# Cross-attention with rotary position encoding, then a sixteen-expert mixture-of-experts layer

A Trainium2 kernel in raw Bass, and a series of changes to it. Each change is traced through the code, then its result is given.

The kernel runs attention over 64 batches as a software pipeline in which every engine walks the same steps r and handles batches at fixed offsets from r. Pool scatters the attention output rows, two copies per token, into per-expert regions of `slots`, as the routing computed on Vector directs. A second loop over NS slot tiles follows: SP feeds a tile into one of eight `xg` slots, PE transposes and multiplies it, Scalar and Vector apply the gated activation, and Pool scatters the result into `results`. SP then gathers the two results of each token into `pair_in`, and Vector adds them, weighted by `gate`, into `X`, which already holds the shared expert's product. Explicit semaphores order the engines, and most wait values in the loops are computed from the step number.

## The inputs

The reference program's inputs, by name, type and shape:

~~~text
x: float32 [64, 64, 256]
ctx_2048: float32 [64, 64, 256]
L0_xattn_Wq: float32 [64, 64]
L0_xattn_bq: float32 [64]
L0_xattn_Wk: float32 [64, 64]
L0_xattn_bk: float32 [64]
L0_xattn_Wv: float32 [64, 64]
L0_xattn_bv: float32 [64]
L0_xattn_Wo: float32 [64, 64]
L0_xattn_bo: float32 [64]
L0_ffn_Wr: float32 [16, 256]
L0_ffn_bias: float32 [16]
L0_ffn_Wg: float32 [16, 256, 128]
L0_ffn_Wu: float32 [16, 256, 128]
L0_ffn_Wd: float32 [16, 128, 256]
L0_ffn_sWg: float32 [256, 128]
L0_ffn_sWu: float32 [256, 128]
L0_ffn_sWd: float32 [128, 256]
~~~

## The kernel

This version passes the check below. Parts that the changes do not touch are left out, as marked.

~~~python
import itertools
from contextlib import ExitStack
import concourse.bass as bass
from concourse import mybir
ALU = mybir.AluOpType
ACT = mybir.ActivationFunctionType
AX = mybir.AxisListType
F32 = mybir.dt.float32
BF16 = mybir.dt.bfloat16
I32 = mybir.dt.int32
class Step:
    def __init__(self, r, i=None, turn=4):
        self.r, self.i, self.turn = r, i, turn
    def batch(self, off=0):
        return self.r + off if self.i is None else self.turn * self.i + (self.r + off)
    def pair(self, off=0):
        h = (self.r + off) // 2
        return h if self.i is None else self.turn // 2 * self.i + h
    def mod(self, n, off=0):
        return (self.r + off) % n
    def odd_pair(self, off=0):
        return (self.r + off) // 2 % 2
    def value(self, per_batch, add):
        v = per_batch * self.r + add
        return v if self.i is None else (self.turn * per_batch) * self.i + v
    def pairs(self, off, per=1, add=0):
        v = per * ((self.r + off) // 2) + add
        return v if self.i is None else (self.turn // 2 * per) * self.i + v
    def turns(self, off, n, per, add=0):
        v = per * ((self.r + off) // n) + add
        return v if self.i is None else (self.turn // n * per) * self.i + v
    def has(self, off, n=64):
        return self.i is not None or 0 <= self.r + off < n
def wait(eng, sem, value, most=None):
    if isinstance(value, int):
        if most is not None:
            value = min(value, most)
        if value <= 0:
            return
    eng.wait_ge(sem, value)
def xattn_moe(nc, x, ctx_in, w6, bias6, rope, ident_in, w_router, b_router, w_gu, w_down,
              shared_gu, shared_down, counts, below, out):
    NB, C, T = 64, 64, 256
    P = 128
    H, D = 8, 8
    ORDER = (0, 2, 4, 6, 1, 3, 5, 7)
    NP = NB // 2
    PARTS = 3
    KR = PARTS * PARTS * D
    MROW = 96
    SCALE = float(D) ** -0.5
    EPS = 1e-5
    E, I = 16, 128
    TT = NP
    NS = 80
    ROW = T + 4
    BIG = 1024.0
    REGION = 4224
    BLANK = E * REGION
    RING = 12
    GROUP = 4
    SIZES = (4,) * 7 + (2, 2)
    GROUPS = len(SIZES)
    W = GROUP * E
    NC = GROUPS * E
    def first_of(g):
        return sum(SIZES[:g])
    def ranked(g, ops):
        return 1 + sum(16 + n for n in SIZES[:g]) + ops
    def placed(g, k):
        return ranked(g, 12 + SIZES[g] + 2 * k + 2)
    EARLY = 28
    SPOTS = ((64, 3), (64, 5), (64, 7), (65, 3), (65, 6), (66, 3), (68, 1), (68, 4), (68, 6), (69, 1), (69, 4),
             (69, 6), (70, 0), (70, 2), (70, 4), (70, 6), *((71, k) for k in range(8)), *((72, k) for k in range(7)))
    def slots_for(g):
        return (2 * P * first_of(g + 1) + E * (P - 1)) // P
    LATE_COPY = 28
    PLACED = [(8 * g + 17, 6) for g in range(6)] + [(61, 6), (66, 1), (69, 2)]
    slots = nc.dram_tensor("slots", (BLANK + P, ROW), F32, kind="Internal").ap()
    results = nc.dram_tensor("results", (2 * TT * P, T), F32, kind="Internal").ap()
    SLOTS = PARTS + 2 * PARTS - 1
    scratch = nc.dram_tensor("parts", (NB, SLOTS, C, T), BF16, kind="Internal").ap()
    with ExitStack() as stack:
        def sb(name, shape, dt=F32):
            return stack.enter_context(nc.sbuf_tensor(name, shape, dt))
        def psum(name):
            return stack.enter_context(nc.psum_tensor(name, [P, 512], F32))
        def sem(name):
            return stack.enter_context(nc.semaphore(name))
        X = sb("X", [P, NP, T])
# ... lines 91 to 109 left out
        QK = sb("QK", [P, 8, H, T], BF16)
        Q = [QK[:, i] for i in range(4)]
        K = [QK[:, 4 + i] for i in range(4)]
        M = sb("M", [P, 2, 2 * H])
# ... lines 114 to 116 left out
        V = [wide[:, 1024 * i:1024 * i + 1024].rearrange("p (s b h e) -> p s b h e", s=2, b=2, h=H) for i in range(2)]
        Pr = [sb(f"Pr{i}", [P, 2 * T]) for i in range(H)]
        Vcols = [wide[:, 1024 * i:1024 * i + 1024] for i in range(2)]
        O = sb("O", [P, T])
        rden = sb("rden", [P, 16])
        On = [sb(f"On{i}", [P, 2, P]) for i in range(2)]
        OT = sb("OT", [P, T])
# ... lines 124 to 127 left out
        ring = sb("ring", [P, RING, ROW])
        xT_all = sb("xT_all", [P, TT, 2, P])
        xTs = [xn[:, i].rearrange("p (c n) -> p c n", c=2) for i in range(2)]
        blank = sb("blank", [P, ROW])[:]
        wr = sb("wr", [P, 2, E])
        wgu = QK[:].bitcast(F32).rearrange("p a h t -> p (a h t)").rearrange("p (e c i) -> p e c i", e=E, c=2)
        wd = sb("wd", [P, E, T])
        late = parts_sb[:].bitcast(F32)
        sgu = late[:, 0:512].rearrange("p (c i) -> p c i", c=2)
        sd = late[:, 512:768]
        cnt = sb("cnt", [P, E + TT + NS + E * E])
        low = sb("low", [P, 2, P])
        br = sb("br", [P, E])
        LG = sb("LG", [P, TT * E])
        route_sb = sb("route_sb", [P, 6, W])
        CU = sb("CU", [P, GROUPS + 1, W])
        GE, PA, PB, OH0, OH1, MM = [route_sb[:, i] for i in range(6)]
        ix = sb("ix", [P, 2, GROUP])[:]
        m1 = sb("m1", [P, 2, TT])[:]
        slot = sb("slot", [P, 2, TT], I32)
        small = sb("small", [P, 3, E])
        base, fill_at, ones = small[:, 0], small[:, 1].bitcast(I32), small[:, 2, 0:1]
        total, n_new, le, use = [sb(name, [P, NC]) for name in ("total", "n_new", "le", "use")]
        n_i = sb("n_i", [P, NC], I32)
        n_f, end, at_row = [sb(name, [P, NC + E]) for name in ("n_f", "end", "at_row")]
        slope, taken_by = sb("slope", [P, 2, NC]), sb("taken_by", [P, 2, NC])
        tab_f = sb("tab_f", [P, 4])
        tile_no = sb("tile_no", [P, 2])
        table = sb("table", [1, 2, P], I32)
        owner, first_row = table[:, 0], table[:, 1]
        prob = On[0][:, 0, :].rearrange("p (k n) -> p k n", n=TT)
        gate = On[1][:, 1, 0:2 * TT].rearrange("p (k n) -> p k n", n=TT)
        Lm, Le = Pr[4], Pr[5]
        own_gu = [Pr[6 + i][:].rearrange("p (c i) -> p c i", c=2) for i in range(2)]
        ids_out = sb("ids_out", [P, 8], mybir.dt.int32)
        xg = wide[:].rearrange("p (a t) -> p a t", a=8)
        sg = work[:, 0:2].rearrange("p a b t -> p a (b t)")
        aT = [work[:, 2 + i].rearrange("p b t -> p (b t)") for i in range(2)]
# ... lines 166 to 175 left out
        S_BANK = (taken[:H], taken[H:])
        S_BACK = [[next(d for d in range(1, 9) if taken[H * m + k - d] == taken[H * m + k]) for k in range(H)]
# ... lines 178 to 253 left out
        s_sa = sem("s_sa")
        s_sd = sem("s_sd")
        s_sx = sem("s_sx")
        s_t = sem("s_t")
        s_te = sem("s_te")
        s_g = sem("s_g")
        s_si = sem("s_si")
        s_a = sem("s_a")
        s_d = sem("s_d")
        s_ye = sem("s_ye")
        s_comb = sem("s_comb")
        s_hs = sem("s_hs")
        s_second = sem("s_second")
        s_xg = [sem(f"s_xg{i}") for i in range(8)]
        s_put = [sem(f"s_put{i}") for i in range(8)]
        s_idc = sem("s_idc")
        s_y = [sem(f"s_y{i}") for i in range(3)]
        s_o = [sem(f"s_o{i}") for i in range(2)]
        FIRST, LAST = -8, 73
        DRAIN = 64
        LOOP = None
        def steps(eng, step, first=FIRST, loop=LOOP, last=LAST, turn=4):
            for b in range(first, loop[0] if loop else last):
                step(Step(b, None, turn))
            if not loop:
                return
            with eng.Fori(loop[0] // turn, loop[1] // turn) as i:
                for r in range(turn):
                    step(Step(r, i, turn))
            for b in range(loop[1], last):
                step(Step(b, None, turn))
        def implied(eng, at, sem_, value):
            if at.r < 16 or at.r >= NS:
                wait(eng, sem_, value)
        PAD = 64
        MINUS = -1.0058441162109375
        Qf, Kf = [q.bitcast(F32) for q in Q], [k.bitcast(F32) for k in K]
        def shared_tile(at, k):
            return SPOTS.index((at.r, k)) if (at.r, k) in SPOTS else -1
        def fill_rows(half, engine):
            _, rows = nc.values_load_multi_w_load_instructions(
                fill_at[0:1, E // 2 * half:E // 2 * (half + 1)], engines=[engine], min_val=0, max_val=BLANK - P,
                skip_runtime_bounds_check_because="a region's first row and a count of at most 4096")
            return rows
        def apart(eng):
            eng.wait_ge(s_w, 48)
        block = stack.enter_context(nc.Block())
        @block.sync
        def _(sp):
            def load_x(g):
                sp.dma_start(X[:, 4 * g:4 * g + 4, :],
                             x.rearrange("(n p) t -> p n t", p=P)[:, 4 * g:4 * g + 4, :]).then_inc(s_x[g], 16)
# ... lines 306 to 312 left out
            def alone(sem_, value):
                wait(sp, sem_, known(value))
            def known(index):
                if not isinstance(index, int):
                    sp.compute_val(index)
                return index
            def load(dst, sems, at, off, pair):
                p = at.odd_pair(off)
                sp.dma_start(dst[:, p:p + 1, :].rearrange("p a t -> p (a t)"),
                             ctx_in.rearrange("(n p) t -> n p t", p=P)[bass.ds(pair, 1), :, :]
                             .rearrange("n p t -> (n p) t")).then_inc(sems[p], 16)
            def weights(n):
                e = 4 * n
                if n == 0:
                    sp.dma_start(wr[:], w_router.rearrange("(c p) i -> p c i", p=P)).then_inc(s_wr, 16)
                    sp.dma_start(br[:], b_router).then_inc(s_wr, 16)
                if n == 1:
                    sp.dma_start(cnt[:], counts).then_inc(s_wr, 16)
                    sp.dma_start(low[:], below).then_inc(s_wr, 16)
                if n == 2:
                    sp.wait_ge(s_blank, 2)
                    sp.dma_start(slots[BLANK:BLANK + P, :], blank).then_inc(s_fill, 16)
                sp.dma_start(wd[:, e:e + 4, :], w_down[e:e + 4].rearrange("e p t -> p e t")).then_inc(s_wx, 16)
            def late_weights():
                for n in range(4):
                    sp.wait_ge(s_ptw[n], (32, 64)[n % 2] * NP // 2)
                sp.dma_start(sgu, shared_gu.rearrange("(c p) i -> p c i", p=P)).then_inc(s_late, 16)
                sp.dma_start(sd, shared_down).then_inc(s_late, 16)
            def expert_weights():
                sp.wait_ge(s_ST, H * NB)
                for e in range(0, E, 4):
                    for c in range(2):
                        sp.dma_start(wgu[:, e:e + 4, c, :],
                                     w_gu.rearrange("e (c p) i -> p e c i", p=P)[:, e:e + 4, c, :]).then_inc(s_gu, 16)
            def step(at):
# ... lines 348 to 352 left out
                if at.i is None and at.r == 60:
                    late_weights()
                if at.i is None and at.r == DRAIN:
                    expert_weights()
                if at.r % 2 == 0 and at.has(8):
# ... lines 358 to 367 left out
                if at.has(3):
                    batch = known(at.batch(3))
                    c = at.mod(4, 3)
                    q_written, k_written = known(at.turns(3, 4, 32, 32)), known(at.turns(3, 4, 64, 64))
                    used = known(at.value(8, 0))
                    alone(s_ptw[2 * at.odd_pair(3)], q_written)
                    alone(s_ptw[2 * at.odd_pair(3) + 1], k_written)
                    alone(s_ST, used)
                    src = scratch[bass.ds(batch, 1)].rearrange("a s c t -> (a s) (c t)")
                    for dst, slot, turn in ((Q[c], 0, 0), (K[c], PARTS, C * T)):
                        g = src[slot:slot + 1]
                        rows = [[H * T, PARTS * D], [turn, PARTS], [1, H * T]]
                        sp.dma_start(dst[0:KR].rearrange("r h t -> r (h t)"),
                                     bass.AP(tensor=g.tensor, offset=g.offset, ap=rows)).then_inc(s_stk[c], 16)
                if at.has(1):
                    alone(s_tme, at.value(1, 2))
                    c = at.mod(4, 1)
                    m = at.mod(2, 1)
                    sp.dma_start(Q[c][MROW:MROW + 2].rearrange("r h t -> r (h t)"), Mt[:, m, :]).then_inc(s_mr[m], 16)
                if at.has(5):
                    pair = known(at.pair(5))
                    alone(s_pt, at.value(1, 6))
                    n, qk_ = at.mod(4, 5), at.mod(2, 5)
                    dst = scratch.rearrange("(n b) s c t -> n b c s t", b=2)
                    for half in range(2):
# ... lines 393 to 401 left out
            def feed(at):
                if at.has(0, NS):
                    read = known(at.value(1, -7))
                    row = early[at.r] if at.i is None and at.r < 8 else nc.values_load(first_row[0:1, bass.ds(at.batch(), 1)], engines=[mybir.EngineType.SP],
                                         min_val=0, max_val=BLANK,
                                         skip_runtime_bounds_check_because="at most the blank tile's row by its minimum")
                    alone(s_idc, read)
                    sp.dma_start(xg[:, at.mod(8), :], slots[bass.ds(row, P), :]).then_inc(s_xg[at.mod(8)], 16)
            sp.wait_ge(s_owner, 1)
            _, early = nc.values_load_multi_w_load_instructions(
                first_row[0:1, 0:8], engines=[mybir.EngineType.SP], min_val=0, max_val=BLANK,
                skip_runtime_bounds_check_because="at most the blank tile's row by its minimum")
            sp.wait_ge(s_first, 16 * TT)
            sp.wait_ge(s_second, 16 * TT)
            sp.wait_ge(s_fill, 16 * (E + 1))
            sp.wait_ge(s_PV, 2 * NB)
            res = results[0:2 * TT * P].rearrange("(k g p n) t -> p g k n t", k=2, n=4, p=P)
            sp.wait_ge(s_sd, EARLY)
            put_rows = [0] * 8
            def gather(g):
                for i in range(8):
                    needed = (slots_for(g) - i + 7) // 8
                    if needed > put_rows[i]:
                        sp.wait_ge(s_put[i], 16 * needed)
                        put_rows[i] = needed
                if g >= 3:
                    sp.wait_ge(s_comb, first_of(g - 2))
                a = first_of(g) % 4
                for k in range(2):
                    sp.dma_start(pair_in[:, g % 3, k, 0:SIZES[g]],
                                 res[:, first_of(g) // 4, k, a:a + SIZES[g]]).then_inc(s_y[g % 3], 16)
            def put_out(g):
                first, end = first_of(g), first_of(g + 1)
                sp.wait_ge(s_comb, end)
                sp.dma_start(out.rearrange("(n p) t -> p n t", p=P)[:, first:end], X[:, first:end, :]).then_inc(s_o[g % 2], 16)
            for n in range(NS):
                if n >= 36 and n % 8 == 4:
                    gather(n // 8 - 4)
# ... lines 440 to 449 left out
            for i in range(2):
                sp.wait_ge(s_o[i], 16 * ((GROUPS - i + 1) // 2))
        @block.gpsimd
        def _(pool):
            pieces = [(w[:], 0.0)]
            for i in range(2):
                pieces += [(V[i][:, :, :, :, 0:8], 0.0), (V[i][:, :, :, :, 9:32], 0.0), (V[i][:, :, :, :, 8:9], 1.0)]
            for n, (piece, fill) in enumerate(pieces):
                wait(pool, s_zero, n)
                nc.gpsimd.memset(piece, fill).then_inc(s_zero, 1)
            pool.wait_ge(s_zero, len(pieces))
            nc.gpsimd.memset(blank, 0.0).then_inc(s_blank, 1)
            pool.wait_ge(s_blank, 1)
            nc.gpsimd.iota(blank[:, T:T + 1].bitcast(mybir.dt.int32), pattern=[[0, 1]], base=2 * TT * P,
                           channel_multiplier=1).then_inc(s_blank, 1)
            pool.wait_ge(s_blank, 2)
            nc.gpsimd.memset(ring[:, :, T + 1:ROW], 0.0).then_inc(s_id, 1)
            nc.gpsimd.iota(tile_no[:, 0:1].bitcast(I32), pattern=[[0, 1]], base=0,
                           channel_multiplier=1).then_inc(s_const, 1)
            numbered = [1]
            STORES = {}
            for g in range(5):
                for k in range(2):
                    STORES[8 * g + 19 + 4 * k] = [("number", g, k, 0, 0), ("store", g, k, 4 * g, 4 * g + 2)]
                    STORES[8 * g + 21 + 4 * k] = [("store", g, k, 4 * g + 2, 4 * g + 4)]
            STORES[59] = [("number", 5, 0, 0, 0), ("store", 5, 0, 20, 22)]
            STORES[60] = [("store", 5, 0, 22, 24)]
            STORES[62] = [("number", 5, 1, 0, 0), ("store", 5, 1, 20, 22)]
            STORES[63] = [("store", 5, 1, 22, 24), ("number", 6, 0, 0, 0), ("store", 6, 0, 24, 26)]
            STORES[64] = [("store", 6, 0, 26, 28)]
            STORES[65] = [("number", 7, 0, 0, 0), ("number", 7, 1, 0, 0), ("number", 6, 1, 0, 0), ("store", 6, 1, 24, 28)]
            STORES[67] = [("store", 7, 0, 28, 30), ("store", 7, 1, 28, 30)]
            def number(g, k):
                first = GROUP * g % RING
                if GROUP * g < LATE_COPY:
                    wait(pool, (s_second, s_first)[k], 16 * GROUP * (g - 2 if k == 0 else g + 1))
                else:
                    first = (first + GROUP * k) % RING
                    wait(pool, s_second, 16 * GROUP * (g - 2 + k))
                nc.gpsimd.iota(ring[:, first:first + GROUP, T:T + 1].bitcast(I32), pattern=[[1, GROUP], [0, 1]],
                               base=TT * P * k + GROUP * P * g, channel_multiplier=GROUP).then_inc(s_id, 1)
                numbered[0] += 1
                pool.wait_ge(s_id, numbered[0])
            def scatter(g, k, first, end):
                pool.wait_ge(s_rt, placed(g, k))
                if k == 1 and first >= LATE_COPY:
                    pool.wait_ge(s_xc, (end - LATE_COPY) // 2)
                for n in range(first, end):
                    row = (n + GROUP * k if n >= LATE_COPY else n) % RING
                    pool.indirect_dma_start(
                        out=slots, out_offset=bass.IndirectOffsetOnAxis(ap=slot[:, k, n:n + 1], axis=0),
                        in_=ring[:, row, :], in_offset=None).then_inc((s_first, s_second)[k], 16)
            def step(at):
                if at.r % 2 == 0 and at.has(-4):
                    p = at.odd_pair(-4)
                    y, t = vv[:, p, 3:4], newton[:, 0:1]
                    if at.pair(-4) % GROUP == 0:
                        wait(pool, s_second, 16 * (at.pair(-4) - RING + GROUP))
                    wait(pool, s_guess, at.pairs(-4, add=1))
                    nc.gpsimd.tensor_tensor(y, vv[:, p, 0:1], newton[:, 1:2], ALU.pow).then_inc(s_nw, 1)
                    wait(pool, s_nw, at.pairs(-4, 3, 1))
                    nc.gpsimd.tensor_tensor(t, mv2[:, p, 0:1], y, ALU.mult).then_inc(s_nw, 1)
                    wait(pool, s_nw, at.pairs(-4, 3, 2))
                    nc.gpsimd.tensor_tensor(vv[:, p, 0:1], newton[:, 2:3], t, ALU.subtract).then_inc(s_nw, 1)
                for what, g, k, first, end in STORES.get(at.r, ()):
                    if what == "number":
                        number(g, k)
                    else:
                        scatter(g, k, first, end)
                if at.has(6):
                    p, h = at.odd_pair(6), at.mod(2)
                    wait(pool, s_rope, at.value(1, 7))
                    wait(pool, s_pt, at.value(1, 5))
                    nc.gpsimd.tensor_tensor(qk[:, h], rc[:, h], rs[:, h], ALU.add).then_inc(s_qk, 1)
                    wait(pool, s_ptw[at.mod(4, 6)], at.turns(6, 4, 64 if h else 32))
                    nc.gpsimd.tensor_tensor(parts[:, p, h, 0, :], rc[:, h], rs[:, h], ALU.add).then_inc(s_p1, 1)
                    wait(pool, s_p1, at.value(1, 7))
                    nc.gpsimd.tensor_tensor(rest[:, h], qk[:, h], parts[:, p, h, 0, :], ALU.subtract).then_inc(s_r1, 1)
                    nc.gpsimd.tensor_tensor(parts[:, p, h, 1, :], qk[:, h], parts[:, p, h, 0, :],
                                            ALU.subtract).then_inc(s_p2, 1)
                if at.has(2):
                    c = at.mod(2)
                    wait(pool, s_red, at.value(8, 24))
                    wait(pool, s_TM, at.value(1, 1))
                    nc.gpsimd.tensor_tensor(Mb[:, c, 0, :], M[:, c, :], newton[:, 2:3].to_broadcast([P, 2 * H]),
                                            ALU.subtract).then_inc(s_hi, 1)
                    wait(pool, s_hi, at.value(1, 3))
                    nc.gpsimd.tensor_tensor(Mb[:, c, 1, :], M[:, c, :], Mb[:, c, 0, :],
                                            ALU.subtract).then_inc(s_msp, 1)
                if at.has(6):
                    p, h = at.odd_pair(6), at.mod(2)
                    wait(pool, s_p2, at.value(1, 7))
                    nc.gpsimd.tensor_tensor(parts[:, p, h, 2, :], rest[:, h], parts[:, p, h, 1, :],
                                            ALU.subtract).then_inc(s_pt, 1)
            steps(pool, step)
            for k in range(2):
                scatter(8, k, 30, 32)
            def put(at):
                if at.has(-2, NS):
                    wait(pool, s_ye, at.value(1, -1))
                    pool.indirect_dma_start(
                        out=results, out_offset=bass.IndirectOffsetOnAxis(
                            ap=ids_out[:, at.mod(8, -2):at.mod(8, -2) + 1], axis=0),
                        in_=ys[at.mod(8, -2)], in_offset=None,
                        bounds_check=2 * TT * P - 1, oob_is_err=False).then_inc(s_put[at.mod(8, -2)], 16)
            steps(pool, put, 0, None, NS + 2)
        @block.scalar
        def _(act):
            act.wait_ge(s_mv1, 4)
            nc.scalar.activation(std1[:, 0:4], mv1[:, 0:4, 1], ACT.Sqrt, bias=eps[:, 0:1]).then_inc(s_std1, 1)
            fills = []
            def shared_silu(n):
                wait(act, s_sa, n - 1)
                wait(act, s_sg, n + 1)
                nc.scalar.activation(sg[:, n % 2, 0:I], up_bank[n % 2][:, 0:I], ACT.Silu).then_inc(s_ssi, 1)
            def step(at):
# ... lines 566 to 573 left out
                for k in range(H):
# ... lines 575 to 600 left out
                    if k == 2 and at.has(1):
                        m = at.mod(2, 1)
                        wait(act, s_TM, at.value(1, 2))
                        wait(act, s_mr[m], at.turns(1, 2, 16))
                        nc.scalar.activation(Mt[:, m, :], bank_a[:].bitcast(BF16)[0:4 * H, 0:P], ACT.Copy).then_inc(s_tme, 1)
                    if k == 2 and at.has(-1):
# ... lines 607 to 623 left out
                    n = shared_tile(at, k)
                    if 0 <= n < EARLY:
                        shared_silu(n)
                    if (at.r, k) == (69, 7):
# ... lines 628 to 637 left out
            def own_weights(n):
                if n % 8 == 0:
                    experts.extend(nc.values_load_multi_w_load_instructions(
                        owner[0:1, n:n + 8], engines=[mybir.EngineType.Activation], min_val=0, max_val=E - 1,
                        skip_runtime_bounds_check_because="a sum of steps that return to 0, at most E - 1")[1])
                wait(act, s_g, n - 1)
                nc.scalar.activation(own_gu[n % 2], wgu[:, bass.ds(experts[n], 1), :, :].rearrange("p a c i -> p (a c) i"),
                                     ACT.Copy).then_inc(s_own, 1)
# ... lines 646 to 648 left out
            def tile(at, n, base):
                if at.has(0, n):
                    implied(act, at, s_g, at.value(1, base - 1))
                    wait(act, s_t, at.value(1, base + 1))
                    nc.scalar.activation(xTs[at.mod(2)][:], tile_bank[at.mod(2)][:, 0:2 * P]
                                         .rearrange("p (c n) -> p c n", c=2), ACT.Copy).then_inc(s_te, 1)
                if at.has(-1, n):
                    if at.i is None and at.r == 1:
                        act.wait_ge(s_sa, EARLY)
                    implied(act, at, s_a, at.value(1, base - 2))
                    wait(act, s_g, at.value(1, base))
# ... lines 660 to 663 left out
            steps(act, lambda at: tile(at, NS, 0), 0, None, NS + 1)
            act.wait_ge(s_a, NS)
            for n in range(EARLY, TT):
                shared_silu(n)
        @block.vector
        def _(dve):
# ... lines 670 to 674 left out
            def stats(first, end):
                for p in range(first, end + 1):
                    if p < end:
                        if p % 4 == 0 or p == first:
                            dve.wait_ge(s_x[p // 4], 16)
                        wait(dve, s_mv1, p - 1)
                        nc.vector.bn_stats(st1[:, p % 2, :], X[:, p, :]).then_inc(s_st1, 1)
                    if p > first:
                        dve.wait_ge(s_st1, p)
                        nc.vector.bn_aggr(mv1[:, p - 1, :], st1[:, (p - 1) % 2, :]).then_inc(s_mv1, 1)
            def scales(first, end):
                dve.wait_ge(s_std1, 1 if first == 0 else 2)
                nc.vector.reciprocal(rstd1[:, first:end], std1[:, first:end]).then_inc(s_rc1, 1)
                dve.wait_ge(s_rc1, 1 if first == 0 else 2)
                nc.vector.scalar_tensor_tensor(shift1[:, first:end], mv1[:, first:end, 0], -1.0,
                                               rstd1[:, first:end], ALU.mult, ALU.mult).then_inc(s_rstd1, 1)
# ... lines 691 to 697 left out
            def then(ins):
                done[0] += 1
                ins.then_inc(s_rt, 1)
                dve.wait_ge(s_rt, done[0])
            def by_expert(t):
                return t[:].rearrange("p (n e) -> p n e", e=E)
            def over_experts(v, n=TT):
                return v.rearrange("p (n o) -> p n o", o=1).to_broadcast([P, n, E])
            def numbers(size):
                return cnt[:, 0:E].rearrange("p (o e) -> p o e", o=1).to_broadcast([P, size, E])
            def by_group(v):
                return v.rearrange("p (g e) -> p g e", e=E)
            def in_groups(v):
                return v.rearrange("p (o e) -> p o e", o=1).to_broadcast([P, GROUPS, E])
            def constants():
                nc.vector.memset(ones, 1.0)
                nc.vector.memset(n_f[:, 0:E], 0.0)
                nc.vector.memset(end[:, 0:1], 0.0)
                nc.vector.memset(at_row[:, NC:NC + 1], float(BLANK))
                nc.vector.memset(by_group(slope[:, 0])[:, :, 0:E - 1], 1.0)
                nc.vector.memset(by_group(slope[:, 0])[:, :, E - 1:E], 1.0 - E)
                nc.vector.memset(CU[:, 0, 0:E], 0.0).then_inc(s_const, 1)
                nc.vector.tensor_scalar(base, cnt[:, 0:E], 1024.0, float(REGION), ALU.add, ALU.mult).then_inc(s_const, 1)
                dve.wait_ge(s_const, 3)
                nc.vector.tensor_copy(tile_no[:, 1:2], tile_no[:, 0:1].bitcast(I32))
                nc.vector.tensor_copy(CU[0:1, 0, 0:E], base[0:1]).then_inc(s_rt, 1)
# ... lines 724 to 762 left out
            DUE = {(60, 3): (6, range(0, 2)), (60, 5): (6, range(2, 4)), (60, 6): (6, range(4, 6)),
# ... lines 764 to 769 left out
            SPREAD = {(0, 6): (0,), (0, 7): (1,), (1, 0): (2,), (1, 1): (3,), (1, 6): (4,), (1, 7): (5,),
                      (2, 1): (6,), (2, 6): (7,), (2, 7): (8,), (3, 0): (9,), (3, 1): (10,), (3, 7): (11,),
                      (4, 1): (12,), (4, 6): (13,), (4, 7): (14,), (5, 0): (15,), (5, 7): (16, 17), (6, 0): (18, 19)}
            def due(at, k):
                if (at.r, k) in DUE:
                    return DUE[at.r, k]
                for g in range(6):
                    if (at.r - 12 - 8 * g, k) in SPREAD:
                        return g, SPREAD[at.r - 12 - 8 * g, k]
                return 0, ()
            def shared_products(n, first, end):
                if first <= n - 1 < end:
                    j = n - 1
                    wait(dve, s_sd, j - 1)
                    wait(dve, s_ssi, j + 1)
                    nc.vector.tensor_tensor(aT[j % 2][:, 0:P], sg[:, j % 2, 0:I], up_bank[j % 2][:, I:2 * I],
                                            ALU.mult).then_inc(s_sa, 1)
                if first <= n - 3 < end:
                    j = n - 3
                    wait(dve, s_sd, j + 1)
                    nc.vector.tensor_tensor(X[:, j, :], X[:, j, :], down_bank[j % 2][:, 0:T],
                                            ALU.add).then_inc(s_sx, 1)
# ... lines 792 to 829 left out
            TABLES = {(69, 5): (0, 1, 2, 3), (69, 7): (4, 5, 6), (70, 1): (7, 8, 9), (70, 3): (10, 11, 12)}
            rest_of_pairs = {-6: (4, 6), -5: (6, 14), -4: (14, 23), -3: (23, NP)}
            def step(at):
                for k in range(H):
# ... lines 834 to 893 left out
                    n = shared_tile(at, k)
                    shared_products(n, 0, EARLY)
                    g, ops = due(at, k)
                    for n in ops:
# ... lines 898 to 914 left out
            def product(at, n, base):
                if at.has(-1, n):
                    if at.i is None and at.r == 1:
                        dve.wait_ge(s_sd, EARLY)
                    implied(dve, at, s_d, at.value(1, base - 2))
                    wait(dve, s_si, at.value(1, base))
                    nc.vector.tensor_tensor(aT[at.mod(2, -1)][:, 0:P], sg[:, at.mod(2, -1), 0:I],
                                            up_bank[at.mod(2, -1)][:, I:2 * I], ALU.mult).then_inc(s_a, 1)
            def slot_products(at):
                product(at, NS, 0)
                if at.has(-1, NS):
                    wait(dve, s_put[at.mod(8, -1)], at.turns(-1, 8, 16))
                    nc.vector.tensor_copy(ids_out[:, at.mod(8, -1):at.mod(8, -1) + 1],
                                          xg[:, at.mod(8, -1), T:T + 1].bitcast(I32)).then_inc(s_idc, 1)
                if at.has(-2, NS):
                    wait(dve, s_d, at.value(1, -1))
                    implied(dve, at, s_put[at.mod(8, -4)], at.turns(-2, 8, 16))
                    nc.vector.tensor_copy(ys[at.mod(8, -2)], down_bank[at.mod(2)][:, 0:T]).then_inc(s_ye, 1)
            def gates(n):
                dve.wait_ge(s_ex, 3)
                if n == 0:
                    then(nc.vector.tensor_reduce(prob[:, 2, :], by_expert(Le), AX.X, ALU.add))
                if n == 1:
                    then(nc.vector.reciprocal(prob[:, 3, :], prob[:, 2, :]))
                if n == 2:
                    then(nc.vector.tensor_tensor(prob[:, 1, :], prob[:, 0, :], prob[:, 3, :], ALU.mult))
                if n == 3:
                    then(nc.vector.scalar_tensor_tensor(prob[:, 2, :], prob[:, 3, :], 1e-9, prob[:, 1, :], ALU.add, ALU.add))
                if n == 4:
                    then(nc.vector.reciprocal(prob[:, 0, :], prob[:, 2, :]))
                if n == 5:
                    nc.vector.tensor_tensor(gate[:, 0, :], prob[:, 3, :], prob[:, 0, :], ALU.mult)
                    then(nc.vector.tensor_tensor(gate[:, 1, :], prob[:, 1, :], prob[:, 0, :], ALU.mult))
            def combine(g, j):
                k, n = j // SIZES[g], j % SIZES[g]
                p = first_of(g) + n
                if j == 0:
                    dve.wait_ge(s_y[g % 3], 32 * (g // 3 + 1))
                    dve.wait_ge(s_sx, first_of(g + 1))
                if k == 1:
                    dve.wait_ge(s_hs, p + 1)
                nc.vector.scalar_tensor_tensor(X[:, p, :], pair_in[:, g % 3, k, n, :], gate[:, k, p:p + 1], X[:, p, :],
                                               ALU.mult, ALU.add).then_inc((s_hs, s_comb)[k], 1)
            def step_of_slots(at):
                slot_products(at)
                if 12 <= at.r < 18:
                    gates(at.r - 12)
                g, j = (at.r - 33) // 8, (at.r - 33) % 8
                if 0 <= g < 6:
                    combine(g, j)
                if at.r >= 81 and g == 6:
                    for j in range(2 * (at.r - 81), 2 * (at.r - 80)):
                        combine(g, j)
            steps(dve, step_of_slots, 0, None, NS + 2)
            dve.wait_ge(s_d, NS)
            for j in range(2, 8):
                combine(6, j)
            for n in range(EARLY + 1, TT + 3):
                shared_products(n, EARLY, TT)
            for g in range(7, GROUPS):
                for j in range(2 * SIZES[g]):
                    combine(g, j)
        @block.tensor
        def _(pe):
            pe.wait_ge(s_wd, 32)
# ... lines 980 to 982 left out
            def held(at, bank, main):
                for sem_, value, most in ((main,) if at.i is not None else (main, *readers(at, bank))):
                    wait(pe, sem_, value, most)
            def readers(at, bank):
                even = at.r % 2 == 0
                if bank is bank_a:
                    return ((s_tme, at.value(1, 1), NB), (s_On, at.value(1, -1), NB),
                            (s_Ve, at.pairs(0 if even else 1, add=1), NP))
                last, norm = (-4, -8) if even else (-3, -7)
                return ((s_rope, at.value(1, 6), NB), (s_BTe, at.pairs(last, add=1), NP),
                        (s_x2, at.pairs(-4 if even else -5, add=1), NP),
                        (s_xte, at.pairs(norm if even else -7, add=1), NP), (s_lge, at.pairs(norm, add=1), NP))
            def shared_matmuls(n, first, end):
# ... lines 996 to 1003 left out
                if first <= n - 2 < end:
# ... lines 1005 to 1007 left out
                    nc.tensor.matmul(down_bank[j % 2][:, 0:T], aT[j % 2][:, 0:P], sd[:],
                                     start=True, stop=True).then_inc(s_sd, 1)
            def values(at, group):
                off = -group
# ... lines 1012 to 1024 left out
            def step(at):
                even = at.r % 2 == 0
                for k in range(H):
# ... lines 1028 to 1038 left out
                    if k == 4 and at.has(6):
# ... lines 1040 to 1043 left out
                        else:
                            wait(pe, s_ck[p], at.turns(5, 4, 16, 16))
                            held(at, bank_b, (s_x2, at.pairs(-3, add=1), NP))
                        source = xn if even else ctx_k
# ... lines 1048 to 1100 left out
                    if even and k == 7 and at.has(2):
                        p = at.odd_pair(2)
                        wait(pe, s_cv[p], at.turns(2, 4, 16, 16))
                        held(at, bank_a, (s_On, at.value(1, 0), NB))
                        if at.i is None:
# ... lines 1106 to 1146 left out
            def tile(at, n, base, load, gate_up, down):
                if at.has(0, n):
# ... lines 1149 to 1151 left out
                    for c in range(2):
                        last = nc.tensor.transpose(tile_bank[at.mod(2)][:, P * c:P * c + P],
                                                   rows_[:, P * c:P * c + P], ident[:])
                    last.then_inc(s_t, 1)
                if at.has(-1, n):
                    m = at.mod(2, -1)
                    implied(pe, at, s_te, at.value(1, base))
                    implied(pe, at, s_a, at.value(1, base - 2))
                    if at.i is None and at.r == 1:
                        pe.wait_ge(s_sa, EARLY)
                    weights = gate_up(at)
                    for u in range(2):
# ... lines 1164 to 1167 left out
                if at.has(-2, n):
                    m = at.mod(2, -2)
                    if at.i is None and at.r == 2:
                        pe.wait_ge(s_sx, EARLY)
                        pe.wait_ge(s_wx, 16 * 4)
                    implied(pe, at, s_ye, at.value(1, base - 3))
# ... lines 1174 to 1178 left out
            def slot_rows(at):
                wait(pe, s_xg[at.mod(8)], at.turns(0, 8, 16, 16))
                return xg[:, at.mod(8), :]
            def slot_gate_up(at):
                wait(pe, s_own, at.value(1, 0))
                own = own_gu[at.mod(2, -1)]
                return lambda c, u: own[:, c, I * u:I * u + I]
            def slot_down(at):
                key = (at.i is None, at.r - 2)
                e = expert[key] if key in expert else expert_of(at, -2)
                if at.i is None:
                    apart(pe)
                return wd[:, bass.ds(e, 1), :].rearrange("p a t -> p (a t)")
            def expert_of(at, off):
                e = nc.values_load(owner[0:1, bass.ds(at.batch(off), 1)], engines=[mybir.EngineType.PE],
                                   min_val=0, max_val=E - 1,
                                   skip_runtime_bounds_check_because="a count of experts, at most E - 1 by its minimum")
                expert[(at.i is None, at.r + off)] = e
                return e
            steps(pe, lambda at: tile(at, NS, 0, slot_rows, slot_gate_up, slot_down), 0, None, NS + 2)
            pe.wait_ge(s_a, NS)
            for n in range(EARLY, TT + 2):
                if n == EARLY + 2:
                    pe.wait_ge(s_ye, NS)
                shared_matmuls(n, EARLY, TT)
def kernel(**inputs):
# ... lines 1205 to 1207 left out
    H, D, T = 8, 8, 256
    x = np.ascontiguousarray(np.asarray(inputs["x"]).reshape(4096, T))
    ctx = np.ascontiguousarray(np.asarray(inputs["ctx_2048"]).reshape(4096, T))
    def by_channel(a, turn=0):
        v = np.asarray(a).reshape(H, D, *np.asarray(a).shape[1:])
        return np.roll(v, -turn, axis=1).swapaxes(0, 1).reshape(np.asarray(a).shape)
# ... lines 1214 to 1219 left out
    ang = np.arange(T, dtype=np.float32)[None, :] * np.tile(freq, 2)[:, None]
    sign = np.where(np.arange(D) < D // 2, -1.0, 1.0).astype(np.float32)[:, None]
    one = np.stack([np.cos(ang), np.sin(ang) * sign], axis=1).astype(np.float32)
    rope = np.tile(np.repeat(one, H, axis=0), (2, 1, 1))
    arrays = {"x_dram": x, "ctx_dram": ctx, "w6": np.ascontiguousarray(w6),
              "bias6": np.ascontiguousarray(np.tile(b6, (2, 1))), "rope": np.ascontiguousarray(rope),
              "ident_dram": np.eye(128, dtype=np.float32)}
    m = {n: np.asarray(inputs["L0_ffn_" + n]) for n in ("Wr", "bias", "Wg", "Wu", "Wd", "sWg", "sWu", "sWd")}
    E, P = 16, 128
# ... lines 1229 to 1231 left out
    arrays |= {
        "w_router": np.ascontiguousarray(m["Wr"].T), "b_router": np.tile(m["bias"][None], (P, 1)),
        "w_gu": np.concatenate([m["Wg"], m["Wu"]], axis=2), "w_down": np.ascontiguousarray(m["Wd"]),
        "s_gu": np.concatenate([m["sWg"], m["sWu"]], axis=1), "s_down": np.ascontiguousarray(m["sWd"]),
        "counts": np.tile(counts, (P, 1)), "below": below,
    }
    nc = bacc.Bacc("TRN2", target_bir_lowering=False, num_devices=1)
    args = [nc.dram_tensor(n, a.shape, mybir.dt.from_np(a.dtype), kind="ExternalInput").ap() for n, a in arrays.items()]
    out = nc.dram_tensor("out", (4096, T), F32, kind="ExternalOutput").ap()
# ... lines 1241 to 1244 left out
~~~

## The check

Each version is built for the chip and then run in the instruction-level simulator with its race detector on. The run must end, and the outputs must be finite and agree with the reference within bounds. A version can fail by a data race (a PSUM bank conflict among them), a semaphore race, a deadlock, NaN or inf, wrong values, a read of memory that it has not written, or a refusal by the build. The simulator fills memory that was never written with NaN and refuses most reads of bytes that still belong to an earlier tile.

## Change 1, to the kernel above

~~~diff
--- before.py
+++ after.py
@@ -52,7 +52,8 @@
     EPS = 1e-5
     E, I = 16, 128
     TT = NP
-    NS = 80
+    NS = 79
+    SLOT_NUMBERS = 80
     ROW = T + 4
     BIG = 1024.0
     REGION = 4224
@@ -135,7 +136,7 @@
         late = parts_sb[:].bitcast(F32)
         sgu = late[:, 0:512].rearrange("p (c i) -> p c i", c=2)
         sd = late[:, 512:768]
-        cnt = sb("cnt", [P, E + TT + NS + E * E])
+        cnt = sb("cnt", [P, E + TT + SLOT_NUMBERS + E * E])
         low = sb("low", [P, 2, P])
         br = sb("br", [P, E])
         LG = sb("LG", [P, TT * E])
@@ -153,6 +154,7 @@
         slope, taken_by = sb("slope", [P, 2, NC]), sb("taken_by", [P, 2, NC])
         tab_f = sb("tab_f", [P, 4])
         tile_no = sb("tile_no", [P, 2])
+        stored = sb("stored", [1, 1])[:]
         table = sb("table", [1, 2, P], I32)
         owner, first_row = table[:, 0], table[:, 1]
         prob = On[0][:, 0, :].rearrange("p (k n) -> p k n", n=TT)
@@ -264,6 +266,7 @@
         s_comb = sem("s_comb")
         s_hs = sem("s_hs")
         s_second = sem("s_second")
+        s_stored = sem("s_stored")
         s_xg = [sem(f"s_xg{i}") for i in range(8)]
         s_put = [sem(f"s_put{i}") for i in range(8)]
         s_idc = sem("s_idc")
@@ -288,6 +291,20 @@
         PAD = 64
         MINUS = -1.0058441162109375
         Qf, Kf = [q.bitcast(F32) for q in Q], [k.bitcast(F32) for k in K]
+        STORES = {}
+        for g in range(5):
+            for k in range(2):
+                STORES[8 * g + 19 + 4 * k] = [("number", g, k, 0, 0), ("store", g, k, 4 * g, 4 * g + 2)]
+                STORES[8 * g + 21 + 4 * k] = [("store", g, k, 4 * g + 2, 4 * g + 4)]
+        STORES[59] = [("number", 5, 0, 0, 0), ("store", 5, 0, 20, 22)]
+        STORES[60] = [("store", 5, 0, 22, 24)]
+        STORES[62] = [("number", 5, 1, 0, 0), ("store", 5, 1, 20, 22)]
+        STORES[63] = [("store", 5, 1, 22, 24), ("number", 6, 0, 0, 0), ("store", 6, 0, 24, 26)]
+        STORES[64] = [("store", 6, 0, 26, 28)]
+        STORES[65] = [("number", 7, 0, 0, 0), ("number", 7, 1, 0, 0), ("number", 6, 1, 0, 0), ("store", 6, 1, 24, 28)]
+        STORES[67] = [("store", 7, 0, 28, 30), ("store", 7, 1, 28, 30)]
+        def held_by_stores(r):
+            return sum(any(what == "store" for what, *_ in STORES[q]) for q in STORES if q <= r)
         def shared_tile(at, k):
             return SPOTS.index((at.r, k)) if (at.r, k) in SPOTS else -1
         def fill_rows(half, engine):
@@ -424,6 +441,8 @@
                     if needed > put_rows[i]:
                         sp.wait_ge(s_put[i], 16 * needed)
                         put_rows[i] = needed
+                if g == 0:
+                    sp.wait_ge(s_sd, EARLY)
                 if g >= 3:
                     sp.wait_ge(s_comb, first_of(g - 2))
                 a = first_of(g) % 4
@@ -467,18 +486,6 @@
             nc.gpsimd.iota(tile_no[:, 0:1].bitcast(I32), pattern=[[0, 1]], base=0,
                            channel_multiplier=1).then_inc(s_const, 1)
             numbered = [1]
-            STORES = {}
-            for g in range(5):
-                for k in range(2):
-                    STORES[8 * g + 19 + 4 * k] = [("number", g, k, 0, 0), ("store", g, k, 4 * g, 4 * g + 2)]
-                    STORES[8 * g + 21 + 4 * k] = [("store", g, k, 4 * g + 2, 4 * g + 4)]
-            STORES[59] = [("number", 5, 0, 0, 0), ("store", 5, 0, 20, 22)]
-            STORES[60] = [("store", 5, 0, 22, 24)]
-            STORES[62] = [("number", 5, 1, 0, 0), ("store", 5, 1, 20, 22)]
-            STORES[63] = [("store", 5, 1, 22, 24), ("number", 6, 0, 0, 0), ("store", 6, 0, 24, 26)]
-            STORES[64] = [("store", 6, 0, 26, 28)]
-            STORES[65] = [("number", 7, 0, 0, 0), ("number", 7, 1, 0, 0), ("number", 6, 1, 0, 0), ("store", 6, 1, 24, 28)]
-            STORES[67] = [("store", 7, 0, 28, 30), ("store", 7, 1, 28, 30)]
             def number(g, k):
                 first = GROUP * g % RING
                 if GROUP * g < LATE_COPY:
@@ -516,6 +523,8 @@
                         number(g, k)
                     else:
                         scatter(g, k, first, end)
+                if at.r in STORES and at.r < DRAIN:
+                    nc.gpsimd.memset(stored, 0.0).then_inc(s_stored, 1)
                 if at.has(6):
                     p, h = at.odd_pair(6), at.mod(2)
                     wait(pool, s_rope, at.value(1, 7))
~~~

The change lowers NS to 79, keeps cnt at its old size through SLOT_NUMBERS, moves STORES outward, has Pool count its stores in s_stored, and adds a wait on s_sd to gather(0). Two things are to be checked: whether 79 slot tiles cover every region that routing can fill, and whether step_of_slots and the loop after it together call combine(6, j) for all eight j.

Two copies of 4096 rows make 8192 rows, 64 full tiles of 128. Each of the 16 experts rounds its region up by at most 127 rows, so at most (8192 + 16 * 127) // 128 = 79 tiles hold anything, the value of `slots_for(8)`. Tiles 0 to 78 cover every region.

`steps(dve, step_of_slots, 0, None, NS + 2)` now ends at r = 80. The guard `if at.r >= 81 and g == 6:` is never true, and the loop behind it starts at j = 2, so `combine(6, 0)` and `combine(6, 1)` are never called. Only `if j == 0:` waits on `s_y[g % 3]`. Gathers 0, 3 and 6 each add 32 to `s_y[0]`; Vector's last wait on it is group 3's, for 64, and group 6's, for 96, is lost.

`combine(6, 2)` therefore reads `pair_in[:, 0, 0, 2, :]` with nothing ordering it after gather(6)'s DMA into those bytes, a data race. Later, `combine(6, 6)` would await 27 on `s_hs` with only 24 + 2 increments issued, but Vector meets the unordered read first.

Verdict: it fails with a data race.

Result: the version failed with a data race.

~~~text
RaceCondition: Single-core race (core 0)
READ(xT_all) without proper synchronization with prior op WRITE(xT_all) that updates s_y0 to 80, but this READ only waited on s_y0 >= 64. The prior op is SDMA packets on HWDGE queue of SP (qSPDynamicHW) engines 0,1,2,3,4,5,6,7,8,9,10,11,12,13,14,15 (#584 on engine 0).
Prior Instruction I-1760 :  SP DMACopy wait:S[s_comb]>=16 out=[dt.float32@xT_all_set:[[8192, 128], [1, 1024]]] in=[dt.float32@results_set+786432:[[1024, 128], [1, 1024]]] queue=qSPDynamicHW mode=Copy oob_is_err=True cce_op=AluOpType.bypass single_packet=False ant_dge_precooked=True  update:S[s_y0]+=16
[cut]
~~~

## Change 2, to the kernel above

This one passes the check and is taken as given; a later change starts from it.

~~~diff
--- before.py
+++ after.py
@@ -288,6 +288,20 @@
         PAD = 64
         MINUS = -1.0058441162109375
         Qf, Kf = [q.bitcast(F32) for q in Q], [k.bitcast(F32) for k in K]
+        STORES = {}
+        for g in range(5):
+            for k in range(2):
+                STORES[8 * g + 19 + 4 * k] = [("number", g, k, 0, 0), ("store", g, k, 4 * g, 4 * g + 2)]
+                STORES[8 * g + 21 + 4 * k] = [("store", g, k, 4 * g + 2, 4 * g + 4)]
+        STORES[59] = [("number", 5, 0, 0, 0), ("store", 5, 0, 20, 22)]
+        STORES[60] = [("store", 5, 0, 22, 24)]
+        STORES[62] = [("number", 5, 1, 0, 0), ("store", 5, 1, 20, 22)]
+        STORES[63] = [("store", 5, 1, 22, 24), ("number", 6, 0, 0, 0), ("store", 6, 0, 24, 26)]
+        STORES[64] = [("store", 6, 0, 26, 28)]
+        STORES[65] = [("number", 7, 0, 0, 0), ("number", 7, 1, 0, 0), ("number", 6, 1, 0, 0), ("store", 6, 1, 24, 28)]
+        STORES[67] = [("store", 7, 0, 28, 30), ("store", 7, 1, 28, 30)]
+        def held_by_stores(r):
+            return sum(any(what == "store" for what, *_ in STORES[q]) for q in STORES if q <= r)
         def shared_tile(at, k):
             return SPOTS.index((at.r, k)) if (at.r, k) in SPOTS else -1
         def fill_rows(half, engine):
~~~

## Change 3, on top of change 2

~~~diff
--- before.py
+++ after.py
@@ -52,7 +52,8 @@
     EPS = 1e-5
     E, I = 16, 128
     TT = NP
-    NS = 80
+    NS = 79
+    SLOT_NUMBERS = 80
     ROW = T + 4
     BIG = 1024.0
     REGION = 4224
@@ -135,7 +136,7 @@
         late = parts_sb[:].bitcast(F32)
         sgu = late[:, 0:512].rearrange("p (c i) -> p c i", c=2)
         sd = late[:, 512:768]
-        cnt = sb("cnt", [P, E + TT + NS + E * E])
+        cnt = sb("cnt", [P, E + TT + SLOT_NUMBERS + E * E])
         low = sb("low", [P, 2, P])
         br = sb("br", [P, E])
         LG = sb("LG", [P, TT * E])
@@ -153,6 +154,7 @@
         slope, taken_by = sb("slope", [P, 2, NC]), sb("taken_by", [P, 2, NC])
         tab_f = sb("tab_f", [P, 4])
         tile_no = sb("tile_no", [P, 2])
+        stored = sb("stored", [1, 1])[:]
         table = sb("table", [1, 2, P], I32)
         owner, first_row = table[:, 0], table[:, 1]
         prob = On[0][:, 0, :].rearrange("p (k n) -> p k n", n=TT)
@@ -264,6 +266,7 @@
         s_comb = sem("s_comb")
         s_hs = sem("s_hs")
         s_second = sem("s_second")
+        s_stored = sem("s_stored")
         s_xg = [sem(f"s_xg{i}") for i in range(8)]
         s_put = [sem(f"s_put{i}") for i in range(8)]
         s_idc = sem("s_idc")
@@ -394,6 +397,8 @@
                         sp.dma_start(dst[0:KR].rearrange("r h t -> r (h t)"),
                                      bass.AP(tensor=g.tensor, offset=g.offset, ap=rows)).then_inc(s_stk[c], 16)
                 if at.has(1):
+                    if at.r in STORES and at.r < DRAIN:
+                        sp.wait_ge(s_stored, held_by_stores(at.r))
                     alone(s_tme, at.value(1, 2))
                     c = at.mod(4, 1)
                     m = at.mod(2, 1)
@@ -481,18 +486,6 @@
             nc.gpsimd.iota(tile_no[:, 0:1].bitcast(I32), pattern=[[0, 1]], base=0,
                            channel_multiplier=1).then_inc(s_const, 1)
             numbered = [1]
-            STORES = {}
-            for g in range(5):
-                for k in range(2):
-                    STORES[8 * g + 19 + 4 * k] = [("number", g, k, 0, 0), ("store", g, k, 4 * g, 4 * g + 2)]
-                    STORES[8 * g + 21 + 4 * k] = [("store", g, k, 4 * g + 2, 4 * g + 4)]
-            STORES[59] = [("number", 5, 0, 0, 0), ("store", 5, 0, 20, 22)]
-            STORES[60] = [("store", 5, 0, 22, 24)]
-            STORES[62] = [("number", 5, 1, 0, 0), ("store", 5, 1, 20, 22)]
-            STORES[63] = [("store", 5, 1, 22, 24), ("number", 6, 0, 0, 0), ("store", 6, 0, 24, 26)]
-            STORES[64] = [("store", 6, 0, 26, 28)]
-            STORES[65] = [("number", 7, 0, 0, 0), ("number", 7, 1, 0, 0), ("number", 6, 1, 0, 0), ("store", 6, 1, 24, 28)]
-            STORES[67] = [("store", 7, 0, 28, 30), ("store", 7, 1, 28, 30)]
             def number(g, k):
                 first = GROUP * g % RING
                 if GROUP * g < LATE_COPY:
@@ -530,6 +523,8 @@
                         number(g, k)
                     else:
                         scatter(g, k, first, end)
+                if at.r in STORES and at.r < DRAIN:
+                    nc.gpsimd.memset(stored, 0.0).then_inc(s_stored, 1)
                 if at.has(6):
                     p, h = at.odd_pair(6), at.mod(2)
                     wait(pool, s_rope, at.value(1, 7))
@@ -559,8 +554,15 @@
             for k in range(2):
                 scatter(8, k, 30, 32)
             def put(at):
+                if at.has(0, NS):
+                    wait(pool, s_xg[at.mod(8)], at.turns(0, 8, 16, 16))
+                    wait(pool, s_put[at.mod(8)], at.turns(0, 8, 16))
+                    wait(pool, s_t, at.value(1, 1))
+                    nc.gpsimd.tensor_copy(ids_out[:, at.mod(8):at.mod(8) + 1],
+                                          xg[:, at.mod(8), T:T + 1].bitcast(I32)).then_inc(s_idc, 1)
                 if at.has(-2, NS):
                     wait(pool, s_ye, at.value(1, -1))
+                    wait(pool, s_idc, at.value(1, -1))
                     pool.indirect_dma_start(
                         out=results, out_offset=bass.IndirectOffsetOnAxis(
                             ap=ids_out[:, at.mod(8, -2):at.mod(8, -2) + 1], axis=0),
@@ -936,13 +938,9 @@
                                             up_bank[at.mod(2, -1)][:, I:2 * I], ALU.mult).then_inc(s_a, 1)
             def slot_products(at):
                 product(at, NS, 0)
-                if at.has(-1, NS):
-                    wait(dve, s_put[at.mod(8, -1)], at.turns(-1, 8, 16))
-                    nc.vector.tensor_copy(ids_out[:, at.mod(8, -1):at.mod(8, -1) + 1],
-                                          xg[:, at.mod(8, -1), T:T + 1].bitcast(I32)).then_inc(s_idc, 1)
                 if at.has(-2, NS):
                     wait(dve, s_d, at.value(1, -1))
-                    implied(dve, at, s_put[at.mod(8, -4)], at.turns(-2, 8, 16))
+                    wait(dve, s_put[at.mod(8, -2)], at.turns(-2, 8, 16))
                     nc.vector.tensor_copy(ys[at.mod(8, -2)], down_bank[at.mod(2)][:, 0:T]).then_inc(s_ye, 1)
             def gates(n):
                 dve.wait_ge(s_ex, 3)
@@ -976,12 +974,9 @@
                 g, j = (at.r - 33) // 8, (at.r - 33) % 8
                 if 0 <= g < 6:
                     combine(g, j)
-                if at.r >= 81 and g == 6:
-                    for j in range(2 * (at.r - 81), 2 * (at.r - 80)):
-                        combine(g, j)
             steps(dve, step_of_slots, 0, None, NS + 2)
             dve.wait_ge(s_d, NS)
-            for j in range(2, 8):
+            for j in range(8):
                 combine(6, j)
             for n in range(EARLY + 1, TT + 3):
                 shared_products(n, EARLY, TT)
~~~

The change sets NS to 79, moves the ids_out copy from Vector to Pool, makes SP wait on s_stored before its Mt DMA, and runs all of combine(6, j) after the slot loop. Two things are to be checked: whether each s_stored wait can be met without work that SP issues later, and whether s_idc shows that every reader of an xg slot is done before feed refills it.

The table has 24 keys below `DRAIN`, each with a store, and Pool adds 1 to `s_stored` after the stores of each. SP asks for 1 at r = 19 up to 23 at r = 62, exactly Pool's count after step r's stores. Those stores need `s_rt` counts from Vector steps up to r - 2: ops 16 and 17 fall at step 8g + 17, the first store at 8g + 19. Pool's step r - 1 needs `s_ptw` from SP's step r - 4. In the printed lines, what SP issues after the wait meets Scalar's `s_mr[m]` wait at step r + 2 and Pool's `s_ptw` wait at r + 3, so no circle closes.

Feed n refills the slot of tile n - 8 once `s_idc` reaches n - 7, after the copies of tiles 0 to n - 8. Pool's copy of tile m first waits for `s_t` to reach m + 1, which PE's last transpose of that tile raises, and then reads column T itself. Transposes and copy are a slot's readers, so both have finished before the refill.

Verdict: it passes the check.

Result: the version passed the check.

## Change 4, on top of change 3

~~~diff
--- before.py
+++ after.py
@@ -435,7 +435,6 @@
             sp.wait_ge(s_fill, 16 * (E + 1))
             sp.wait_ge(s_PV, 2 * NB)
             res = results[0:2 * TT * P].rearrange("(k g p n) t -> p g k n t", k=2, n=4, p=P)
-            sp.wait_ge(s_sd, EARLY)
             put_rows = [0] * 8
             def gather(g):
                 for i in range(8):
~~~

The change deletes SP's wait for s_sd to reach EARLY, which stood ahead of the slot feeds and the gathers. Two things are to be checked: whether the DMAs of feed write no bytes of xg that earlier work may still be using, and whether the remaining waits in gather order the first writes of pair_in after the early shared matmuls' reads of any bytes it shares.

`xg` is a view of `wide`. The earlier printed views of `wide` are `V` and `Vcols`, which attention uses, and `sp.wait_ge(s_PV, 2 * NB)`, 128 counts for 64 batches, still precedes the first feed. In the printed lines, the early shared tiles use `sg` and `aT` in `work`, `sgu` and `sd` in `parts_sb`, and `X`. Feeds from tile 8 on wait for `s_idc` to reach n - 7, which Pool raises only after PE's transposes of the old tile, by `s_t`. No feed depends on the deleted line.

For gather(0), `slots_for(0)` is 3056 // 128 = 23, so SP waits for 48 on `s_put[0]` to `s_put[6]` and 32 on `s_put[7]`. Every put waits for `s_ye`, whose first increment is Vector's copy into `ys` at r = 2. At r = 1 Vector has already passed `dve.wait_ge(s_sd, EARLY)`, so all 28 early down matmuls are complete, and the up products that made their `aT` before them. The chain `s_sd`, `s_ye`, `s_put` therefore holds every `pair_in` write behind those reads.

Verdict: it passes the check.

Result: the version passed the check.

## Change 5, on top of change 3

~~~diff
--- before.py
+++ after.py
@@ -435,7 +435,6 @@
             sp.wait_ge(s_fill, 16 * (E + 1))
             sp.wait_ge(s_PV, 2 * NB)
             res = results[0:2 * TT * P].rearrange("(k g p n) t -> p g k n t", k=2, n=4, p=P)
-            sp.wait_ge(s_sd, EARLY)
             put_rows = [0] * 8
             def gather(g):
                 for i in range(8):
@@ -443,6 +442,8 @@
                     if needed > put_rows[i]:
                         sp.wait_ge(s_put[i], 16 * needed)
                         put_rows[i] = needed
+                if g == 0:
+                    sp.wait_ge(s_sd, EARLY)
                 if g >= 3:
                     sp.wait_ge(s_comb, first_of(g - 2))
                 a = first_of(g) % 4
~~~

The change moves SP's wait for s_sd to reach EARLY from ahead of the slot feeds into gather(0), after its s_put waits. Two things are to be checked: whether the feeds now issued before that wait write no bytes of xg still in use, and whether the wait in gather(0) comes before every write of pair_in.

The feeds write `xg`, which is `wide` seen as eight slots. Attention's `V` and `Vcols` are the other printed views of `wide`, and SP passes `sp.wait_ge(s_PV, 2 * NB)`, 128, before any feed. The first eight feeds have an `s_idc` value n - 7 of 0 or less and wait for nothing more; feed 8 needs 1, the copy of tile 0, which itself followed `s_t` for that tile. The matmuls counted by `s_sd` read `aT` in `work` and `sd` in `parts_sb`, so the feeds need no order against them.

In the printed lines, `pair_in` is written only in `gather`, whose calls begin with group 0 at n = 36. There the wait for 28 stands before the loop `for k in range(2):` that issues both DMAs. The sequencer that issues a DMA holds it until its waits pass, so groups 1 onward are issued later still. The wait can always be met: the `s_put` counts just before it need `s_ye`, and Vector raises that only after its own `dve.wait_ge(s_sd, EARLY)` at r = 1.

Verdict: it passes the check.

Result: the version passed the check.

## Change 6, on top of change 3

~~~diff
--- before.py
+++ after.py
@@ -397,8 +397,6 @@
                         sp.dma_start(dst[0:KR].rearrange("r h t -> r (h t)"),
                                      bass.AP(tensor=g.tensor, offset=g.offset, ap=rows)).then_inc(s_stk[c], 16)
                 if at.has(1):
-                    if at.r in STORES and at.r < DRAIN:
-                        sp.wait_ge(s_stored, held_by_stores(at.r))
                     alone(s_tme, at.value(1, 2))
                     c = at.mod(4, 1)
                     m = at.mod(2, 1)
@@ -443,6 +441,8 @@
                     if needed > put_rows[i]:
                         sp.wait_ge(s_put[i], 16 * needed)
                         put_rows[i] = needed
+                if g == 0:
+                    sp.wait_ge(s_sd, EARLY)
                 if g >= 3:
                     sp.wait_ge(s_comb, first_of(g - 2))
                 a = first_of(g) % 4
~~~

The change removes SP's s_stored wait before the Mt DMA, leaves Pool's memsets that increment s_stored, and adds a second wait on s_sd in gather(0). Two things are to be checked: whether the DMA from Mt into Q[c] is ordered after every conflicting access by the remaining waits, and whether the memsets of stored are ordered among themselves with nothing waiting on s_stored.

At step r the DMA reads `Mt[:, m, :]` for batch r + 1 and writes rows 96 and 97 of `Q[c]`. Its `s_tme` wait for r + 2 follows Scalar's copy into that half of `Mt`. Scalar first waited for `s_mr[m]` to reach 16 * ((r + 1) // 2), so batch r - 3's DMA into the same rows has landed. The stack DMAs write rows 0 to 71 only. Readers of batch r - 3 are done too: SP has waited for `s_ST` at 8r, batches 0 to r - 1, and the 480 asked at r = 60 covers batches 58 and 59 for r = 61 and 62.

`stored` is one element on partition 0. `s_stored` rises to 24 unread. The added `s_sd` wait repeats one SP has already passed.

Verdict: it passes the check.

Result: the version passed the check.
